# A change to a kernel

A Trainium2 kernel in Tile for eight cores. Each change is traced through the code before it is run; then its result is given, and at the end why.

## The inputs

From the reference program:

~~~python
kernel_name = 'mk_adj_preln_d4_adj_r2_604ab9'
~~~

The reference program's inputs, by name, type and shape, before any split over the cores:

~~~text
x: bfloat16 [4096, 128]
adj: bfloat16 [4096, 4096]
L0_gnn_W: bfloat16 [128, 128]
L0_gnn_b: bfloat16 [128]
L0_gnn_gamma: bfloat16 [128]
L0_gnn_beta: bfloat16 [128]
L1_gnn_W: bfloat16 [128, 128]
L1_gnn_b: bfloat16 [128]
L2_gnn_W: bfloat16 [128, 128]
L2_gnn_B: bfloat16 [128]
L2_gnn_mu: bfloat16 [1]
L2_gnn_sigma: bfloat16 [1]
L3_gnn_weight: bfloat16 [128, 128]
L3_gnn_bias: bfloat16 [128]
~~~

## The kernel

This version passes the check below.

~~~python
from contextlib import ExitStack
import concourse.bass as bass
from concourse import mybir
BF = mybir.dt.bfloat16
F32 = mybir.dt.float32
ACT = mybir.ActivationFunctionType
ALU = mybir.AluOpType
AX = mybir.AxisListType
def input_shard_spec():
    a = ("core_a", "core_b", "hbm")
    return {"x": (a, None), "adj": (a, None)}
def kernel(tc, ins, outs):
    nc = tc.nc
    adj, out = ins["adj"], outs[0]
    G = [list(range(8))]
    with ExitStack() as es:
        pool = es.enter_context(tc.sbuf_pool(name="sb", bufs=1))
        st = es.enter_context(tc.sbuf_pool(name="st", bufs=3))
        ps = es.enter_context(tc.psum_pool(name="ps", bufs=2))
        def T(shape, dt, name, tag=None):
            return pool.tile(shape, dt, name=name, tag=tag or name)
        xn = T([128, 4, 128], BF, "xn")
        nc.sync.dma_start(out=xn[:], in_=ins["x"][:, :].rearrange("(p t) f -> p t f", t=4))
        W = [T([128, 128], BF, n) for n in ["L0_gnn_W", "L1_gnn_W", "L2_gnn_W", "L3_gnn_weight"]]
        nc.scalar.dma_start(out=W[0][:], in_=ins["L0_gnn_W"][:, :])
        b0 = T([128, 128], BF, "b0")
        nc.scalar.dma_start(out=b0[:], in_=bass.AP(ins["L0_gnn_b"], 0, [[0, 128], [1, 128]]))
        nc.scalar.preload_act_table_set("natural_log")
        raw = [[T([128, 1024], BF, f"raw{t}{c}") for c in range(4)] for t in range(4)]
        adjv = adj[:, :].rearrange("(p t) c -> t p c", t=4)
        for t in range(4):
            for c in range(4):
                nc.sync.dma_start(out=raw[t][c][:], in_=adjv[t][:, c * 1024:(c + 1) * 1024])
        B2 = T([128, 128], BF, "B2")
        musg = T([128, 2], BF, "musg")
        cols = T([128, 3], BF, "cols")
        b3 = T([1, 128], BF, "b3")
        for k, n in enumerate(["L1_gnn_W", "L2_gnn_W", "L3_gnn_weight"]):
            nc.gpsimd.dma_start(out=W[k + 1][:], in_=ins[n][:, :])
        nc.gpsimd.dma_start(out=B2[:], in_=bass.AP(ins["L2_gnn_B"], 0, [[0, 128], [1, 128]]))
        nc.gpsimd.dma_start(out=musg[:, 0:1], in_=bass.AP(ins["L2_gnn_mu"], 0, [[0, 128], [1, 1]]))
        nc.gpsimd.dma_start(out=musg[:, 1:2], in_=bass.AP(ins["L2_gnn_sigma"], 0, [[0, 128], [1, 1]]))
        for k, n in enumerate(["L0_gnn_gamma", "L0_gnn_beta", "L1_gnn_b"]):
            nc.gpsimd.dma_start(out=cols[:, k:k + 1], in_=bass.AP(ins[n], 0, [[1, 128], [1, 1]]))
        nc.gpsimd.dma_start(out=b3[:], in_=bass.AP(ins["L3_gnn_bias"], 0, [[128, 1], [1, 128]]))
        pid = nc.vector.partition_id()
        ident = T([128, 128], BF, "ident")
        nc.gpsimd.memset(ident[:], 1.0)
        nc.gpsimd.affine_select(out=ident[:], in_=ident[:], pattern=[[-1, 128]], compare_op=ALU.is_equal,
                                fill=0.0, base=0, channel_multiplier=1)
        ones = T([128, 128], BF, "ones")
        nc.gpsimd.memset(ones[:], 1.0)
        onesf = T([128, 128], F32, "onesf")
        nc.gpsimd.memset(onesf[:], 1.0)
        odiv = T([128, 1], BF, "odiv")
        nc.gpsimd.memset(odiv[:], 1.0 / 128)
        mhalf = T([128, 4], F32, "mhalf")
        nc.gpsimd.memset(mhalf[:], -0.5)
        tiny = T([128, 1], F32, "tiny")
        nc.gpsimd.memset(tiny[:], 1e-12)
        cen = T([128, 128], BF, "cen")
        nc.vector.tensor_scalar(cen[:], ident[:], -1.0 / 128, None, ALU.add)
        nid = T([128, 128], BF, "nid")
        nc.vector.tensor_scalar(nid[:], ident[:], -1.0, 1.0, ALU.mult, ALU.add)
        at = [T([128, 32, 128], BF, f"at{b}") for b in range(4)]
        S = [T([128, 32, 128], BF, f"S{b}") for b in range(4)]
        bnst = T([128, 4, 6], F32, "bnst")
        bnall = T([128, 8, 24], F32, "bnall")
        ev0 = [T([128, 8, 128], BF, f"ev0{q}") for q in range(4)]
        def bcst(cc, s, dst, src):
            inc = cc.remote_dma_broadcast_einops(dst, src, remote_sem=s, repeat="R p f -> S p R f")
            cc.wait_inc(s, inc, acquire=[dst])
        def blk(b):
            return slice(b * 128, (b + 1) * 128)
        xT = T([128, 512], BF, "xT")
        res = [xT]
        def ln_blk(b, Wl, emit):
            xc = ps.tile([128, 128], F32, name="xc", tag="m")
            for k, r in enumerate(res):
                nc.tensor.matmul(xc[:], lhsT=cen[:], rhs=r[:, blk(b)], start=k == 0, stop=k == len(res) - 1)
            xs = st.tile([128, 128], BF, name="xs")
            nc.vector.tensor_copy(xs[:], xc[:])
            sq = st.tile([128, 128], BF, name="sq")
            nc.vector.tensor_tensor(sq[:], xs[:], xs[:], ALU.mult)
            hh = st.tile([128, 128], BF, name="hh")
            nc.vector.tensor_scalar(hh[:], xs[:], 0.0, None, ALU.max)
            pv = ps.tile([128, 1], F32, name="pv", tag="m")
            nc.tensor.matmul(pv[:], lhsT=sq[:], rhs=odiv[:], start=True, stop=True)
            pw = ps.tile([128, 128], F32, name="pw", tag="tp")
            nc.tensor.matmul(pw[:], lhsT=hh[:], rhs=Wl[:], start=True, stop=True)
            rst = st.tile([128, 1], F32, name="rst")
            nc.vector.tensor_scalar(rst[:], pv[:], 1e-5, None, ALU.add)
            nc.gpsimd.tensor_tensor(rst[:], rst[:], mhalf[:, 0:1], ALU.pow)
            emit(pw, rst)
        rsp = T([128, 20], F32, "rsp")
        jd = T([128, 1024], BF, "jd")
        dn = T([128, 4], F32, "dn")
        d3 = T([128, 4], F32, "d3")
        d3m = T([128, 4], F32, "d3m")
        s0n = T([128, 4, 128], F32, "s0n")
        mine0 = [T([128, 128], BF, f"mine0{b}") for b in range(4)]
        dbc = T([128, 512], F32, "dbc")
        y0 = T([128, 512], F32, "y0")
        with tc.collective(replica_groups=G, shared_outs=[e[:] for e in ev0] + [bnall[:]], sems=5) as cc:
            xps = ps.tile([128, 512], BF, name="xps", tag="m")
            for t in range(4):
                nc.tensor.transpose(xps[:, blk(t)], xn[:, t, :], ident[:])
            nc.vector.tensor_copy(xT[:], xps[:])
            for b in range(4):
                ln_blk(b, W[0], lambda pw, rst: nc.vector.scalar_tensor_tensor(
                    s0n[:, b, :], pw[:], rst[:], b0[:], ALU.mult, ALU.add))
            def trans(b):
                for c in range(4):
                    tp = ps.tile([128, 8, 128], BF, name="tp")
                    for k in range(8):
                        rr, q = k // 4, k % 4
                        nc.tensor.transpose(tp[:, k, :], raw[b][c][:, rr * 512 + q:(rr + 1) * 512:4], ident[:])
                    nc.vector.tensor_copy(at[b][:, c * 8:(c + 1) * 8, :], tp[:])
            def rsum(b):
                for c in range(4):
                    o = rsp[:, b * 5 + c:b * 5 + c + 1]
                    src = raw[b][c]
                    if b < 3 and c < 3 or (b == 3 and c == 0):
                        ja = st.tile([128, 1024], BF, name="ja", bufs=1)
                        nc.scalar.activation(ja[:], src[:], ACT.Copy, accum_out=o)
                    else:
                        nc.vector.tensor_scalar(jd[:], src[:], 1.0, None, ALU.mult, ALU.add, accum_out=o)
                rs = st.tile([128, 1], F32, name="rs")
                nc.vector.reduce_sum(rs[:], rsp[:, b * 5:b * 5 + 4], axis=AX.X)
                nc.vector.tensor_scalar(dn[:, b:b + 1], rs[:], 1e-6, None, ALU.add)
                nc.gpsimd.tensor_tensor(dn[:, b:b + 1], dn[:, b:b + 1], mhalf[:, 0:1], ALU.pow)
                nc.vector.tensor_scalar(mine0[b][:], s0n[:, b, :], dn[:, b:b + 1], None, ALU.mult)
                bcst(cc, cc.sems[b], ev0[b][:], mine0[b][:])
                nc.vector.tensor_scalar(d3[:, b:b + 1], rs[:], 1.0, 1e-30, ALU.add, ALU.max)
                nc.vector.tensor_scalar(d3m[:, b:b + 1], rs[:], 1.0, 0.0, ALU.add, ALU.is_gt)
                dg = st.tile([128, 128], F32, name="dg", bufs=2)
                nc.vector.tensor_scalar(dg[:], ident[:], dn[:, b:b + 1], None, ALU.mult)
                dps = ps.tile([128, 128], F32, name="dps", tag="m")
                nc.tensor.matmul(dps[:], lhsT=onesf[:], rhs=dg[:], start=True, stop=True)
                nc.vector.tensor_copy(dbc[:, blk(b)], dps[:])
            acc = [ps.tile([128, 128], F32, name=f"acc{b}", bufs=1) for b in range(4)]
            def unit0(q, b):
                for r in range(8):
                    nc.tensor.matmul(acc[b][:], lhsT=ev0[q][:, r, :], rhs=at[b][:, r * 4 + q, :],
                                     start=q == 0 and r == 0, stop=q == 3 and r == 7)
            trans(0)
            rsum(0)
            trans(1)
            rsum(1)
            unit0(0, 0)
            unit0(0, 1)
            trans(2)
            rsum(2)
            for u in [(1, 0), (1, 1), (0, 2), (1, 2)]:
                unit0(*u)
            trans(3)
            rsum(3)
            for u in [(2, 0), (2, 1), (2, 2), (0, 3), (1, 3), (2, 3), (3, 0), (3, 1), (3, 2), (3, 3)]:
                unit0(*u)
            for b in range(4):
                nc.vector.tensor_tensor(y0[:, blk(b)], acc[b][:], dbc[:, blk(b)], ALU.mult)
                nc.vector.bn_stats(bnst[:, b, :], y0[:, blk(b)])
            bcst(cc, cc.sems[4], bnall[:], bnst[:].rearrange("p a b -> p (a b)"))
        nc.gpsimd.tensor_tensor(d3[:], d3[:], mhalf[:], ALU.pow)
        nc.vector.tensor_tensor(d3[:], d3[:], d3m[:], ALU.mult)
        colf = T([128, 3], F32, "colf")
        nc.vector.tensor_copy(colf[:], cols[:])
        hb1 = T([128, 1], F32, "hb1")
        nc.vector.tensor_scalar(hb1[:], colf[:, 2:3], 0.5, None, ALU.mult)
        msf = T([128, 2], F32, "msf")
        nc.vector.tensor_copy(msf[:], musg[:])
        gc = T([128, 4], F32, "gc")
        nc.vector.reciprocal(gc[:, 0:1], msf[:, 0:1])
        nc.vector.tensor_scalar(gc[:, 1:2], gc[:, 0:1], 2.0, None, ALU.mult)
        nc.vector.tensor_tensor(gc[:, 2:3], msf[:, 1:2], msf[:, 1:2], ALU.mult)
        nc.vector.reciprocal(gc[:, 2:3], gc[:, 2:3])
        nc.vector.tensor_scalar(gc[:, 2:3], gc[:, 2:3], -0.5, None, ALU.mult)
        nc.vector.tensor_tensor(gc[:, 3:4], gc[:, 0:1], gc[:, 0:1], ALU.mult)
        nc.vector.tensor_tensor(gc[:, 3:4], gc[:, 3:4], gc[:, 2:3], ALU.mult)
        ev = [[T([128, 8, 128], BF, f"ev{l}{q}", tag=f"raw{l}{q}") for q in range(4)] for l in range(4)]
        ev.append([T([128, 8, 128], BF, f"ev4{q}", tag=f"ev0{q}") for q in range(4)])
        mine = [[T([128, 128], BF, f"mine{l}{b}") for b in range(4)] for l in range(5)]
        with tc.collective(replica_groups=G, shared_outs=[e[:] for l in ev for e in l], sems=20) as cc:
            def send(l, b):
                bcst(cc, cc.sems[l * 4 + b], ev[l][b][:], mine[l][b][:])
            ORDER = [(0, 0), (0, 1), (1, 0), (1, 1), (2, 0), (2, 1), (0, 2), (1, 2),
                     (3, 0), (3, 1), (2, 2), (3, 2), (0, 3), (1, 3), (2, 3), (3, 3)]
            def agg(l, M, done):
                acc = [ps.tile([128, 128], F32, name=f"acc{b}", bufs=1) for b in range(4)]
                for q, b in ORDER:
                    for r in range(8):
                        nc.tensor.matmul(acc[b][:], lhsT=ev[l][q][:, r, :], rhs=M[b][:, r * 4 + q, :],
                                         start=q == 0 and r == 0, stop=q == 3 and r == 7)
                    if q == 3:
                        done(b, acc[b])
            mv = T([128, 2], F32, "mv")
            nc.vector.bn_aggr(mv[:], bnall[:].rearrange("p a b -> p (a b)"))
            ab = T([128, 2], F32, "ab")
            nc.vector.tensor_scalar(ab[:, 0:1], mv[:, 1:2], 1e-5, None, ALU.add)
            nc.gpsimd.tensor_tensor(ab[:, 0:1], ab[:, 0:1], mhalf[:, 0:1], ALU.pow)
            nc.vector.tensor_tensor(ab[:, 0:1], ab[:, 0:1], colf[:, 0:1], ALU.mult)
            nc.vector.scalar_tensor_tensor(ab[:, 1:2], mv[:, 0:1], ab[:, 0:1], colf[:, 1:2], ALU.mult, ALU.subtract)
            r0 = T([128, 512], BF, "r0")
            res.append(r0)
            def scaled(l, b):
                def emit(pw, rst):
                    nc.vector.tensor_scalar(mine[l][b][:], pw[:], rst[:], None, ALU.mult)
                    send(l, b)
                return emit
            for b in range(4):
                t0 = st.tile([128, 128], F32, name="t0")
                nc.vector.tensor_scalar(t0[:], y0[:, blk(b)], ab[:, 0:1], ab[:, 1:2], ALU.mult, ALU.subtract)
                nc.vector.tensor_scalar(r0[:, blk(b)], t0[:], 0.0, None, ALU.max)
                ln_blk(b, W[1], scaled(0, b))
            def silu(dst, a):
                th = st.tile([128, 128], F32, name="th")
                nc.scalar.activation(th[:], a[:], ACT.Tanh, bias=hb1[:], scale=0.5)
                zb = st.tile([128, 128], F32, name="zb")
                nc.vector.tensor_scalar(zb[:], a[:], colf[:, 2:3], 0.5, ALU.add, ALU.mult)
                nc.vector.scalar_tensor_tensor(dst, th[:], 1.0, zb[:], ALU.add, ALU.mult)
            x1 = T([128, 512], BF, "x1")
            def l1a(b, a):
                silu(x1[:, blk(b)], a)
                pw = ps.tile([128, 128], F32, name="pw", tag="tp")
                nc.tensor.matmul(pw[:], lhsT=x1[:, blk(b)], rhs=W[1][:], start=True, stop=True)
                nc.vector.tensor_copy(mine[1][b][:], pw[:])
                send(1, b)
            agg(0, at, l1a)
            r1 = T([128, 512], BF, "r1")
            res.append(r1)
            def l1b(b, a):
                silu(r1[:, blk(b)], a)
                def emit(pw, rst):
                    nc.vector.scalar_tensor_tensor(mine[2][b][:], pw[:], rst[:], B2[:], ALU.mult, ALU.add)
                    send(2, b)
                ln_blk(b, W[2], emit)
            agg(1, at, l1b)
            for b in range(4):
                Sf = S[b][:].rearrange("p a b -> p (a b)")
                af = at[b][:].rearrange("p a b -> p (a b)")
                nc.vector.tensor_scalar(Sf, af, 0.5, None, ALU.is_lt)
                d = Sf[:, bass.ds(pid * 512 + b * 128, 128)]
                nc.vector.tensor_tensor(d, d, nid[:], ALU.mult)
            CH = 1024
            us = {}
            for b in range(4):
                for c in range(4096 // CH):
                    u = T([128, CH], F32, f"u{b}{c}")
                    us[b, c] = u
                    nc.scalar.activation(u[:], at[b][:].rearrange("p a b -> p (a b)")[:, c * CH:(c + 1) * CH], ACT.Ln, bias=tiny[:])
            for b in range(4):
                for c in range(4096 // CH):
                    u = us[b, c]
                    sl = S[b][:].rearrange("p a b -> p (a b)")[:, c * CH:(c + 1) * CH]
                    nc.scalar.activation(u[:], u[:], ACT.Exp, scale=-1.0)
                    nc.vector.scalar_tensor_tensor(u[:], u[:], gc[:, 1:2], u[:], ALU.subtract, ALU.mult)
                    e = st.tile([128, CH], BF, name="e", bufs=2)
                    nc.scalar.activation(e[:], u[:], ACT.Exp, scale=gc[:, 2:3], bias=gc[:, 3:4])
                    nc.vector.tensor_tensor(sl, sl, e[:], ALU.mult)
            r2 = T([128, 512], BF, "r2")
            res.append(r2)
            def l2(b, a):
                nc.vector.tensor_copy(r2[:, blk(b)], a[:])
                def emit(pw, rst):
                    nc.vector.tensor_scalar(mine[3][b][:], pw[:], rst[:], d3[:, b:b + 1], ALU.mult, ALU.mult)
                    send(3, b)
                ln_blk(b, W[3], emit)
            agg(2, S, l2)
            rn = T([128, 4, 128], F32, "rn")
            for b in range(4):
                pr = ps.tile([128, 128], F32, name="pr", tag="tp")
                for k, r in enumerate(res):
                    nc.tensor.matmul(pr[:], lhsT=r[:, blk(b)], rhs=ident[:], start=k == 0, stop=False)
                nc.tensor.matmul(pr[:], lhsT=ones[0:1, :], rhs=b3[:], start=False, stop=True)
                nc.vector.tensor_copy(rn[:, b, :], pr[:])
            po = [ps.tile([128, 128], F32, name=f"acc{b}", bufs=1) for b in range(4)]
            outv = out[:, :].rearrange("(r p b) f -> b p r f", r=8, b=4, p=128)
            for q, b in ORDER:
                if q == 0:
                    nc.tensor.matmul(po[b][:], lhsT=ident[:], rhs=mine[3][b][:], start=True, stop=False)
                for r in range(8):
                    nc.tensor.matmul(po[b][:], lhsT=at[b][:, r * 4 + q, :], rhs=ev[3][q][:, r, :],
                                     start=False, stop=q == 3 and r == 7)
                if q == 3:
                    nc.vector.scalar_tensor_tensor(mine[4][b][:], po[b][:], d3[:, b:b + 1], rn[:, b, :], ALU.mult, ALU.add)
                    send(4, b)
                    nc.sync.dma_start(out=outv[b], in_=ev[4][b][:])
~~~

## The check

Each version is built for the chip and then run in the instruction-level simulator with its race detector on. The run must end, and the outputs must be finite and agree with the reference within bounds. A version can fail by a data race, a semaphore race, a deadlock, NaN or inf, wrong values, a read of memory that it has not written, or a refusal by the build. The simulator fills memory that was never written with NaN and refuses most reads of bytes that still belong to an earlier tile. Tile gives a tile its slot at its first write; tiles of one tag take their slots in the order in which the code first writes them, while other ready work may be reordered; a deadlock over slots is found when the kernel is built.

## Change 1, to the kernel above

~~~diff
--- before.py
+++ after.py
@@ -25,7 +25,7 @@
         nc.scalar.dma_start(out=W[0][:], in_=ins["L0_gnn_W"][:, :])
         b0 = T([128, 128], BF, "b0")
         nc.scalar.dma_start(out=b0[:], in_=bass.AP(ins["L0_gnn_b"], 0, [[0, 128], [1, 128]]))
-        nc.scalar.preload_act_table_set("natural_log")
+        nc.scalar.preload_act_table_set("natural_log_exp_and_others")
         raw = [[T([128, 1024], BF, f"raw{t}{c}") for c in range(4)] for t in range(4)]
         adjv = adj[:, :].rearrange("(p t) c -> t p c", t=4)
         for t in range(4):
@@ -35,29 +35,29 @@
         musg = T([128, 2], BF, "musg")
         cols = T([128, 3], BF, "cols")
         b3 = T([1, 128], BF, "b3")
+        nc.sync.dma_start(out=musg[:, 0:1], in_=bass.AP(ins["L2_gnn_mu"], 0, [[0, 128], [1, 1]]))
+        nc.sync.dma_start(out=musg[:, 1:2], in_=bass.AP(ins["L2_gnn_sigma"], 0, [[0, 128], [1, 1]]))
+        for k, n in enumerate(["L0_gnn_gamma", "L0_gnn_beta", "L1_gnn_b"]):
+            nc.sync.dma_start(out=cols[:, k:k + 1], in_=bass.AP(ins[n], 0, [[1, 128], [1, 1]]))
         for k, n in enumerate(["L1_gnn_W", "L2_gnn_W", "L3_gnn_weight"]):
-            nc.gpsimd.dma_start(out=W[k + 1][:], in_=ins[n][:, :])
-        nc.gpsimd.dma_start(out=B2[:], in_=bass.AP(ins["L2_gnn_B"], 0, [[0, 128], [1, 128]]))
-        nc.gpsimd.dma_start(out=musg[:, 0:1], in_=bass.AP(ins["L2_gnn_mu"], 0, [[0, 128], [1, 1]]))
-        nc.gpsimd.dma_start(out=musg[:, 1:2], in_=bass.AP(ins["L2_gnn_sigma"], 0, [[0, 128], [1, 1]]))
-        for k, n in enumerate(["L0_gnn_gamma", "L0_gnn_beta", "L1_gnn_b"]):
-            nc.gpsimd.dma_start(out=cols[:, k:k + 1], in_=bass.AP(ins[n], 0, [[1, 128], [1, 1]]))
-        nc.gpsimd.dma_start(out=b3[:], in_=bass.AP(ins["L3_gnn_bias"], 0, [[128, 1], [1, 128]]))
+            nc.sync.dma_start(out=W[k + 1][:], in_=ins[n][:, :])
+        nc.sync.dma_start(out=B2[:], in_=bass.AP(ins["L2_gnn_B"], 0, [[0, 128], [1, 128]]))
+        nc.sync.dma_start(out=b3[:], in_=bass.AP(ins["L3_gnn_bias"], 0, [[128, 1], [1, 128]]))
         pid = nc.vector.partition_id()
         ident = T([128, 128], BF, "ident")
         nc.gpsimd.memset(ident[:], 1.0)
         nc.gpsimd.affine_select(out=ident[:], in_=ident[:], pattern=[[-1, 128]], compare_op=ALU.is_equal,
                                 fill=0.0, base=0, channel_multiplier=1)
-        ones = T([128, 128], BF, "ones")
-        nc.gpsimd.memset(ones[:], 1.0)
-        onesf = T([128, 128], F32, "onesf")
-        nc.gpsimd.memset(onesf[:], 1.0)
         odiv = T([128, 1], BF, "odiv")
         nc.gpsimd.memset(odiv[:], 1.0 / 128)
         mhalf = T([128, 4], F32, "mhalf")
         nc.gpsimd.memset(mhalf[:], -0.5)
         tiny = T([128, 1], F32, "tiny")
         nc.gpsimd.memset(tiny[:], 1e-12)
+        ones = T([128, 128], BF, "ones")
+        nc.gpsimd.memset(ones[:], 1.0)
+        onesf = T([128, 128], F32, "onesf")
+        nc.gpsimd.memset(onesf[:], 1.0)
         cen = T([128, 128], BF, "cen")
         nc.vector.tensor_scalar(cen[:], ident[:], -1.0 / 128, None, ALU.add)
         nid = T([128, 128], BF, "nid")
@@ -72,28 +72,107 @@
             cc.wait_inc(s, inc, acquire=[dst])
         def blk(b):
             return slice(b * 128, (b + 1) * 128)
+        class Plan:
+            now, act, aq, late = 0.0, 0.0, [], []
+        P = Plan()
+        P.aq, P.late = [], []
+        def later(t, fn):
+            P.late.append((t, len(P.late), fn))
+        def flush(t):
+            while True:
+                due = [e for e in P.late if e[0] <= t]
+                if due:
+                    e = min(due)
+                    P.late[P.late.index(e)] = (1e9, e[1], None)
+                    e[2]()
+                    continue
+                if P.aq and max(P.act, P.aq[0][0]()) <= t:
+                    ready, cost, fn = P.aq.pop(0)
+                    P.act = max(P.act, ready()) + cost
+                    fn(P.act)
+                    continue
+                break
+        def step(dt):
+            P.now += dt
+            flush(P.now)
         xT = T([128, 512], BF, "xT")
         res = [xT]
-        def ln_blk(b, Wl, emit):
-            xc = ps.tile([128, 128], F32, name="xc", tag="m")
-            for k, r in enumerate(res):
-                nc.tensor.matmul(xc[:], lhsT=cen[:], rhs=r[:, blk(b)], start=k == 0, stop=k == len(res) - 1)
+        def ln_blk(b, Wl, emit, gap=0.53):
+            lnp = ps.tile([128, 512], F32, name="lnp", tag="m")
             xs = st.tile([128, 128], BF, name="xs")
-            nc.vector.tensor_copy(xs[:], xc[:])
             sq = st.tile([128, 128], BF, name="sq")
-            nc.vector.tensor_tensor(sq[:], xs[:], xs[:], ALU.mult)
             hh = st.tile([128, 128], BF, name="hh")
-            nc.vector.tensor_scalar(hh[:], xs[:], 0.0, None, ALU.max)
-            pv = ps.tile([128, 1], F32, name="pv", tag="m")
-            nc.tensor.matmul(pv[:], lhsT=sq[:], rhs=odiv[:], start=True, stop=True)
-            pw = ps.tile([128, 128], F32, name="pw", tag="tp")
-            nc.tensor.matmul(pw[:], lhsT=hh[:], rhs=Wl[:], start=True, stop=True)
             rst = st.tile([128, 1], F32, name="rst")
-            nc.vector.tensor_scalar(rst[:], pv[:], 1e-5, None, ALU.add)
-            nc.gpsimd.tensor_tensor(rst[:], rst[:], mhalf[:, 0:1], ALU.pow)
-            emit(pw, rst)
-        rsp = T([128, 20], F32, "rsp")
-        jd = T([128, 1024], BF, "jd")
+            rr = list(res)
+            def one():
+                for k, r in enumerate(rr):
+                    nc.tensor.matmul(lnp[:, 0:128], lhsT=cen[:], rhs=r[:, blk(b)], start=k == 0, stop=k == len(rr) - 1)
+                nc.vector.tensor_copy(xs[:], lnp[:, 0:128])
+                nc.vector.tensor_tensor(sq[:], xs[:], xs[:], ALU.mult)
+                nc.vector.tensor_scalar(hh[:], xs[:], 0.0, None, ALU.max)
+            def two():
+                nc.tensor.matmul(lnp[:, 256:257], lhsT=sq[:], rhs=odiv[:], start=True, stop=True)
+                nc.tensor.matmul(lnp[:, 128:256], lhsT=hh[:], rhs=Wl[:], start=True, stop=True)
+                nc.vector.tensor_scalar(rst[:], lnp[:, 256:257], 1e-5, None, ALU.add)
+                nc.gpsimd.tensor_tensor(rst[:], rst[:], mhalf[:, 0:1], ALU.pow)
+            def three():
+                emit(lnp[:, 128:256], rst)
+            return one, two, three
+        es.enter_context(tc.manual_schedule(engines={mybir.EngineType.PE, mybir.EngineType.DVE,
+                                                     mybir.EngineType.Activation, mybir.EngineType.Pool}))
+        colf = T([128, 3], F32, "colf")
+        hb1 = T([128, 1], F32, "hb1")
+        msf = T([128, 2], F32, "msf")
+        gc = T([128, 4], F32, "gc")
+        def consts():
+            nc.vector.tensor_copy(colf[:], cols[:])
+            nc.vector.tensor_scalar(hb1[:], colf[:, 2:3], 0.5, None, ALU.mult)
+            nc.vector.tensor_copy(msf[:], musg[:])
+            nc.vector.reciprocal(gc[:, 0:1], msf[:, 0:1])
+            nc.vector.tensor_scalar(gc[:, 1:2], gc[:, 0:1], 2.0, None, ALU.mult)
+            nc.vector.tensor_tensor(gc[:, 2:3], msf[:, 1:2], msf[:, 1:2], ALU.mult)
+            nc.vector.reciprocal(gc[:, 2:3], gc[:, 2:3])
+            nc.vector.tensor_scalar(gc[:, 2:3], gc[:, 2:3], -0.5, None, ALU.mult)
+            nc.vector.tensor_tensor(gc[:, 3:4], gc[:, 0:1], gc[:, 0:1], ALU.mult)
+            nc.vector.tensor_tensor(gc[:, 3:4], gc[:, 3:4], gc[:, 2:3], ALU.mult)
+        u = [T([128, 4096], F32, f"u{b}") for b in range(4)]
+        flat = [[m[b][:].rearrange("p a b -> p (a b)") for b in range(4)] for m in (at, S)]
+        def mask(b):
+            nc.vector.tensor_scalar(flat[1][b], flat[0][b], 0.5, None, ALU.is_lt)
+            d = flat[1][b][:, bass.ds(pid * 512 + b * 128, 128)]
+            nc.vector.tensor_tensor(d, d, nid[:], ALU.mult)
+        def lnop(b, h):
+            sl = slice(h * 2048, (h + 1) * 2048)
+            nc.scalar.activation(u[b][:, sl], flat[0][b][:, sl], ACT.Ln, bias=tiny[:])
+        CH = 1024
+        NCH = 4096 // CH
+        qdone = {}
+        def uop(k):
+            b, c = divmod(k, NCH)
+            x = u[b][:, c * CH:(c + 1) * CH]
+            def q():
+                nc.vector.scalar_tensor_tensor(x, x, gc[:, 1:2], x, ALU.subtract, ALU.mult)
+            def fn(t):
+                nc.scalar.activation(x, x, ACT.Exp, scale=-1.0)
+                qdone[k] = t + 1.6
+                later(t + 0.2, q)
+            return (lambda: 0.0), 0.95, fn
+        def eop(k):
+            b, c = divmod(k, NCH)
+            x = u[b][:, c * CH:(c + 1) * CH]
+            def fn(t):
+                e = st.tile([128, CH], BF, name="e", bufs=3)
+                nc.scalar.activation(e[:], x, ACT.Exp, scale=gc[:, 2:3], bias=gc[:, 3:4])
+                def mul():
+                    s = flat[1][b][:, c * CH:(c + 1) * CH]
+                    if k % 4 == 3:
+                        nc.vector.tensor_tensor(s, s, e[:], ALU.mult)
+                    else:
+                        for h in range(2):
+                            hs = slice(h * CH // 2, (h + 1) * CH // 2)
+                            nc.gpsimd.tensor_tensor(s[:, hs], s[:, hs], e[:, hs], ALU.mult)
+                later(t + 0.2, mul)
+            return (lambda: qdone.get(k, 1e8)), 1.13, fn
         dn = T([128, 4], F32, "dn")
         d3 = T([128, 4], F32, "d3")
         d3m = T([128, 4], F32, "d3m")
@@ -106,77 +185,139 @@
             for t in range(4):
                 nc.tensor.transpose(xps[:, blk(t)], xn[:, t, :], ident[:])
             nc.vector.tensor_copy(xT[:], xps[:])
-            for b in range(4):
-                ln_blk(b, W[0], lambda pw, rst: nc.vector.scalar_tensor_tensor(
-                    s0n[:, b, :], pw[:], rst[:], b0[:], ALU.mult, ALU.add))
-            def trans(b):
-                for c in range(4):
-                    tp = ps.tile([128, 8, 128], BF, name="tp")
-                    for k in range(8):
-                        rr, q = k // 4, k % 4
-                        nc.tensor.transpose(tp[:, k, :], raw[b][c][:, rr * 512 + q:(rr + 1) * 512:4], ident[:])
-                    nc.vector.tensor_copy(at[b][:, c * 8:(c + 1) * 8, :], tp[:])
+            lx = ps.tile([128, 512], F32, name="lnp", tag="m")
+            nc.tensor.matmul(lx[:], lhsT=cen[:], rhs=xT[:], start=True, stop=True)
+            xs0 = T([128, 512], BF, "xs0")
+            sq0 = T([128, 512], BF, "sq0")
+            hh0 = T([128, 512], BF, "hh0")
+            rst0 = T([128, 4], F32, "rst0")
+            nc.vector.tensor_copy(xs0[:], lx[:])
+            nc.vector.tensor_tensor(sq0[:], xs0[:], xs0[:], ALU.mult)
+            nc.vector.tensor_scalar(hh0[:], xs0[:], 0.0, None, ALU.max)
+            def tchunk(b, c):
+                tp = ps.tile([128, 8, 128], BF, name="tp")
+                for k in range(8):
+                    rr, q = k // 4, k % 4
+                    nc.tensor.transpose(tp[:, k, :], raw[b][c][:, rr * 512 + q:(rr + 1) * 512:4], ident[:])
+                nc.vector.tensor_copy(at[b][:, c * 8:(c + 1) * 8, :], tp[:])
+            rsps = {}
+            def rchunk(b, c):
+                if c == 0:
+                    rsps[b] = ps.tile([128, 512], F32, name="rsps", tag="m")
+                for k in range(c * 8, c * 8 + 8):
+                    nc.tensor.matmul(rsps[b][:, 0:1], lhsT=at[b][:, k, :], rhs=ones[:, 0:1], start=k == 0, stop=k == 31)
             def rsum(b):
-                for c in range(4):
-                    o = rsp[:, b * 5 + c:b * 5 + c + 1]
-                    src = raw[b][c]
-                    if b < 3 and c < 3 or (b == 3 and c == 0):
-                        ja = st.tile([128, 1024], BF, name="ja", bufs=1)
-                        nc.scalar.activation(ja[:], src[:], ACT.Copy, accum_out=o)
-                    else:
-                        nc.vector.tensor_scalar(jd[:], src[:], 1.0, None, ALU.mult, ALU.add, accum_out=o)
-                rs = st.tile([128, 1], F32, name="rs")
-                nc.vector.reduce_sum(rs[:], rsp[:, b * 5:b * 5 + 4], axis=AX.X)
-                nc.vector.tensor_scalar(dn[:, b:b + 1], rs[:], 1e-6, None, ALU.add)
+                rs = rsps[b][:, 0:1]
+                nc.vector.tensor_scalar(dn[:, b:b + 1], rs, 1e-6, None, ALU.add)
                 nc.gpsimd.tensor_tensor(dn[:, b:b + 1], dn[:, b:b + 1], mhalf[:, 0:1], ALU.pow)
+                nc.vector.tensor_scalar(d3[:, b:b + 1], rs, 1.0, 1e-30, ALU.add, ALU.max)
+                nc.vector.tensor_scalar(d3m[:, b:b + 1], rs, 1.0, 0.0, ALU.add, ALU.is_gt)
+            def rsend(b):
                 nc.vector.tensor_scalar(mine0[b][:], s0n[:, b, :], dn[:, b:b + 1], None, ALU.mult)
                 bcst(cc, cc.sems[b], ev0[b][:], mine0[b][:])
-                nc.vector.tensor_scalar(d3[:, b:b + 1], rs[:], 1.0, 1e-30, ALU.add, ALU.max)
-                nc.vector.tensor_scalar(d3m[:, b:b + 1], rs[:], 1.0, 0.0, ALU.add, ALU.is_gt)
+            def rdbc(b):
                 dg = st.tile([128, 128], F32, name="dg", bufs=2)
                 nc.vector.tensor_scalar(dg[:], ident[:], dn[:, b:b + 1], None, ALU.mult)
-                dps = ps.tile([128, 128], F32, name="dps", tag="m")
-                nc.tensor.matmul(dps[:], lhsT=onesf[:], rhs=dg[:], start=True, stop=True)
-                nc.vector.tensor_copy(dbc[:, blk(b)], dps[:])
+                nc.tensor.matmul(rsps[b][:, 128:256], lhsT=onesf[:], rhs=dg[:], start=True, stop=True)
+                nc.vector.tensor_copy(dbc[:, blk(b)], rsps[b][:, 128:256])
             acc = [ps.tile([128, 128], F32, name=f"acc{b}", bufs=1) for b in range(4)]
             def unit0(q, b):
                 for r in range(8):
                     nc.tensor.matmul(acc[b][:], lhsT=ev0[q][:, r, :], rhs=at[b][:, r * 4 + q, :],
                                      start=q == 0 and r == 0, stop=q == 3 and r == 7)
-            trans(0)
+            def lnh(b, h):
+                P.act = max(P.act, 7.5 + 3.3 * b + 1.6 * h) + 1.9
+                lnop(b, h)
+            tchunk(0, 0)
+            pv0 = ps.tile([128, 512], F32, name="lnp", tag="m")
+            for b in range(4):
+                nc.tensor.matmul(pv0[:, b:b + 1], lhsT=sq0[:, blk(b)], rhs=odiv[:], start=True, stop=True)
+            nc.vector.tensor_scalar(rst0[:], pv0[:, 0:4], 1e-5, None, ALU.add)
+            nc.gpsimd.tensor_tensor(rst0[:], rst0[:], mhalf[:], ALU.pow)
+            pw0 = ps.tile([128, 512], F32, name="lnp", tag="m")
+            for b in range(4):
+                nc.tensor.matmul(pw0[:, blk(b)], lhsT=hh0[:, blk(b)], rhs=W[0][:], start=True, stop=True)
+            tchunk(0, 1)
+            lnh(0, 0)
+            for b in range(4):
+                nc.vector.scalar_tensor_tensor(s0n[:, b, :], pw0[:, blk(b)], rst0[:, b:b + 1], b0[:], ALU.mult, ALU.add)
+            rchunk(0, 0)
+            tchunk(0, 2)
+            rchunk(0, 1)
+            tchunk(0, 3)
+            lnh(0, 1)
+            rchunk(0, 2)
+            tchunk(1, 0)
+            rchunk(0, 3)
             rsum(0)
-            trans(1)
+            tchunk(1, 1)
+            lnh(1, 0)
+            rsend(0)
+            rchunk(1, 0)
+            tchunk(1, 2)
+            rdbc(0)
+            rchunk(1, 1)
+            tchunk(1, 3)
+            lnh(1, 1)
+            rchunk(1, 2)
+            unit0(0, 0)
+            tchunk(2, 0)
+            rchunk(1, 3)
             rsum(1)
-            unit0(0, 0)
             unit0(0, 1)
-            trans(2)
+            tchunk(2, 1)
+            lnh(2, 0)
+            rsend(1)
+            rchunk(2, 0)
+            tchunk(2, 2)
+            rdbc(1)
+            rchunk(2, 1)
+            unit0(1, 0)
+            tchunk(2, 3)
+            lnh(2, 1)
+            rchunk(2, 2)
+            unit0(1, 1)
+            tchunk(3, 0)
+            rchunk(2, 3)
             rsum(2)
-            for u in [(1, 0), (1, 1), (0, 2), (1, 2)]:
-                unit0(*u)
-            trans(3)
+            unit0(0, 2)
+            tchunk(3, 1)
+            lnh(3, 0)
+            rsend(2)
+            rchunk(3, 0)
+            unit0(1, 2)
+            tchunk(3, 2)
+            rdbc(2)
+            rchunk(3, 1)
+            tchunk(3, 3)
+            lnh(3, 1)
+            rchunk(3, 2)
+            rchunk(3, 3)
             rsum(3)
-            for u in [(2, 0), (2, 1), (2, 2), (0, 3), (1, 3), (2, 3), (3, 0), (3, 1), (3, 2), (3, 3)]:
-                unit0(*u)
-            for b in range(4):
+            consts()
+            for e in [(0, 3), (1, 3)]:
+                unit0(*e)
+            rsend(3)
+            rdbc(3)
+            for e in [(2, 0), (2, 1), (2, 2), (2, 3)]:
+                unit0(*e)
+            nc.gpsimd.tensor_tensor(d3[:], d3[:], mhalf[:], ALU.pow)
+            nc.vector.tensor_tensor(d3[:], d3[:], d3m[:], ALU.mult)
+            mask(0)
+            mask(1)
+            for b in range(4):
+                unit0(3, b)
                 nc.vector.tensor_tensor(y0[:, blk(b)], acc[b][:], dbc[:, blk(b)], ALU.mult)
                 nc.vector.bn_stats(bnst[:, b, :], y0[:, blk(b)])
             bcst(cc, cc.sems[4], bnall[:], bnst[:].rearrange("p a b -> p (a b)"))
-        nc.gpsimd.tensor_tensor(d3[:], d3[:], mhalf[:], ALU.pow)
-        nc.vector.tensor_tensor(d3[:], d3[:], d3m[:], ALU.mult)
-        colf = T([128, 3], F32, "colf")
-        nc.vector.tensor_copy(colf[:], cols[:])
-        hb1 = T([128, 1], F32, "hb1")
-        nc.vector.tensor_scalar(hb1[:], colf[:, 2:3], 0.5, None, ALU.mult)
-        msf = T([128, 2], F32, "msf")
-        nc.vector.tensor_copy(msf[:], musg[:])
-        gc = T([128, 4], F32, "gc")
-        nc.vector.reciprocal(gc[:, 0:1], msf[:, 0:1])
-        nc.vector.tensor_scalar(gc[:, 1:2], gc[:, 0:1], 2.0, None, ALU.mult)
-        nc.vector.tensor_tensor(gc[:, 2:3], msf[:, 1:2], msf[:, 1:2], ALU.mult)
-        nc.vector.reciprocal(gc[:, 2:3], gc[:, 2:3])
-        nc.vector.tensor_scalar(gc[:, 2:3], gc[:, 2:3], -0.5, None, ALU.mult)
-        nc.vector.tensor_tensor(gc[:, 3:4], gc[:, 0:1], gc[:, 0:1], ALU.mult)
-        nc.vector.tensor_tensor(gc[:, 3:4], gc[:, 3:4], gc[:, 2:3], ALU.mult)
+        P.aq.append(uop(0))
+        for k in range(4 * NCH):
+            if k + 1 < 4 * NCH:
+                P.aq.append(uop(k + 1))
+            P.aq.append(eop(k))
+        mask(2)
+        P.now = 24.5
+        later(32.0, lambda: mask(3))
         ev = [[T([128, 8, 128], BF, f"ev{l}{q}", tag=f"raw{l}{q}") for q in range(4)] for l in range(4)]
         ev.append([T([128, 8, 128], BF, f"ev4{q}", tag=f"ev0{q}") for q in range(4)])
         mine = [[T([128, 128], BF, f"mine{l}{b}") for b in range(4)] for l in range(5)]
@@ -185,12 +326,14 @@
                 bcst(cc, cc.sems[l * 4 + b], ev[l][b][:], mine[l][b][:])
             ORDER = [(0, 0), (0, 1), (1, 0), (1, 1), (2, 0), (2, 1), (0, 2), (1, 2),
                      (3, 0), (3, 1), (2, 2), (3, 2), (0, 3), (1, 3), (2, 3), (3, 3)]
+            UNIT = 0.53
             def agg(l, M, done):
                 acc = [ps.tile([128, 128], F32, name=f"acc{b}", bufs=1) for b in range(4)]
                 for q, b in ORDER:
                     for r in range(8):
                         nc.tensor.matmul(acc[b][:], lhsT=ev[l][q][:, r, :], rhs=M[b][:, r * 4 + q, :],
                                          start=q == 0 and r == 0, stop=q == 3 and r == 7)
+                    step(UNIT)
                     if q == 3:
                         done(b, acc[b])
             mv = T([128, 2], F32, "mv")
@@ -200,79 +343,78 @@
             nc.gpsimd.tensor_tensor(ab[:, 0:1], ab[:, 0:1], mhalf[:, 0:1], ALU.pow)
             nc.vector.tensor_tensor(ab[:, 0:1], ab[:, 0:1], colf[:, 0:1], ALU.mult)
             nc.vector.scalar_tensor_tensor(ab[:, 1:2], mv[:, 0:1], ab[:, 0:1], colf[:, 1:2], ALU.mult, ALU.subtract)
+            flush(P.now)
             r0 = T([128, 512], BF, "r0")
             res.append(r0)
             def scaled(l, b):
                 def emit(pw, rst):
-                    nc.vector.tensor_scalar(mine[l][b][:], pw[:], rst[:], None, ALU.mult)
+                    nc.vector.tensor_scalar(mine[l][b][:], pw, rst[:], None, ALU.mult)
                     send(l, b)
                 return emit
+            parts = []
             for b in range(4):
                 t0 = st.tile([128, 128], F32, name="t0")
                 nc.vector.tensor_scalar(t0[:], y0[:, blk(b)], ab[:, 0:1], ab[:, 1:2], ALU.mult, ALU.subtract)
                 nc.vector.tensor_scalar(r0[:, blk(b)], t0[:], 0.0, None, ALU.max)
-                ln_blk(b, W[1], scaled(0, b))
+                parts.append(ln_blk(b, W[1], scaled(0, b)))
+                parts[b][0]()
+                step(0.9)
+                if b >= 1:
+                    parts[b - 1][1]()
+                    parts[b - 1][2]()
+            step(0.3)
+            parts[3][1]()
+            parts[3][2]()
+            step(1.5)
             def silu(dst, a):
                 th = st.tile([128, 128], F32, name="th")
                 nc.scalar.activation(th[:], a[:], ACT.Tanh, bias=hb1[:], scale=0.5)
+                P.act += 0.25
                 zb = st.tile([128, 128], F32, name="zb")
                 nc.vector.tensor_scalar(zb[:], a[:], colf[:, 2:3], 0.5, ALU.add, ALU.mult)
                 nc.vector.scalar_tensor_tensor(dst, th[:], 1.0, zb[:], ALU.add, ALU.mult)
             x1 = T([128, 512], BF, "x1")
             def l1a(b, a):
                 silu(x1[:, blk(b)], a)
-                pw = ps.tile([128, 128], F32, name="pw", tag="tp")
-                nc.tensor.matmul(pw[:], lhsT=x1[:, blk(b)], rhs=W[1][:], start=True, stop=True)
-                nc.vector.tensor_copy(mine[1][b][:], pw[:])
-                send(1, b)
+                def rest():
+                    pw = ps.tile([128, 128], F32, name="pw", tag="tp")
+                    nc.tensor.matmul(pw[:], lhsT=x1[:, blk(b)], rhs=W[1][:], start=True, stop=True)
+                    nc.vector.tensor_copy(mine[1][b][:], pw[:])
+                    send(1, b)
+                later(P.now + 1.0, rest)
             agg(0, at, l1a)
             r1 = T([128, 512], BF, "r1")
             res.append(r1)
+            def chain(b, Wl, emit, t):
+                one, two, three = ln_blk(b, Wl, emit)
+                later(t, one)
+                later(t + 0.5, two)
+                later(t + 1.5, three)
             def l1b(b, a):
                 silu(r1[:, blk(b)], a)
                 def emit(pw, rst):
-                    nc.vector.scalar_tensor_tensor(mine[2][b][:], pw[:], rst[:], B2[:], ALU.mult, ALU.add)
+                    nc.vector.scalar_tensor_tensor(mine[2][b][:], pw, rst[:], B2[:], ALU.mult, ALU.add)
                     send(2, b)
-                ln_blk(b, W[2], emit)
+                chain(b, W[2], emit, P.now + 1.0)
             agg(1, at, l1b)
-            for b in range(4):
-                Sf = S[b][:].rearrange("p a b -> p (a b)")
-                af = at[b][:].rearrange("p a b -> p (a b)")
-                nc.vector.tensor_scalar(Sf, af, 0.5, None, ALU.is_lt)
-                d = Sf[:, bass.ds(pid * 512 + b * 128, 128)]
-                nc.vector.tensor_tensor(d, d, nid[:], ALU.mult)
-            CH = 1024
-            us = {}
-            for b in range(4):
-                for c in range(4096 // CH):
-                    u = T([128, CH], F32, f"u{b}{c}")
-                    us[b, c] = u
-                    nc.scalar.activation(u[:], at[b][:].rearrange("p a b -> p (a b)")[:, c * CH:(c + 1) * CH], ACT.Ln, bias=tiny[:])
-            for b in range(4):
-                for c in range(4096 // CH):
-                    u = us[b, c]
-                    sl = S[b][:].rearrange("p a b -> p (a b)")[:, c * CH:(c + 1) * CH]
-                    nc.scalar.activation(u[:], u[:], ACT.Exp, scale=-1.0)
-                    nc.vector.scalar_tensor_tensor(u[:], u[:], gc[:, 1:2], u[:], ALU.subtract, ALU.mult)
-                    e = st.tile([128, CH], BF, name="e", bufs=2)
-                    nc.scalar.activation(e[:], u[:], ACT.Exp, scale=gc[:, 2:3], bias=gc[:, 3:4])
-                    nc.vector.tensor_tensor(sl, sl, e[:], ALU.mult)
             r2 = T([128, 512], BF, "r2")
             res.append(r2)
             def l2(b, a):
                 nc.vector.tensor_copy(r2[:, blk(b)], a[:])
                 def emit(pw, rst):
-                    nc.vector.tensor_scalar(mine[3][b][:], pw[:], rst[:], d3[:, b:b + 1], ALU.mult, ALU.mult)
+                    nc.vector.tensor_scalar(mine[3][b][:], pw, rst[:], d3[:, b:b + 1], ALU.mult, ALU.mult)
                     send(3, b)
-                ln_blk(b, W[3], emit)
+                chain(b, W[3], emit, P.now + 0.5)
             agg(2, S, l2)
             rn = T([128, 4, 128], F32, "rn")
-            for b in range(4):
+            def resid(b):
                 pr = ps.tile([128, 128], F32, name="pr", tag="tp")
                 for k, r in enumerate(res):
                     nc.tensor.matmul(pr[:], lhsT=r[:, blk(b)], rhs=ident[:], start=k == 0, stop=False)
                 nc.tensor.matmul(pr[:], lhsT=ones[0:1, :], rhs=b3[:], start=False, stop=True)
                 nc.vector.tensor_copy(rn[:, b, :], pr[:])
+            for b in range(4):
+                later(P.now + 2.0 + 0.5 * b, lambda b=b: resid(b))
             po = [ps.tile([128, 128], F32, name=f"acc{b}", bufs=1) for b in range(4)]
             outv = out[:, :].rearrange("(r p b) f -> b p r f", r=8, b=4, p=128)
             for q, b in ORDER:
@@ -281,7 +423,9 @@
                 for r in range(8):
                     nc.tensor.matmul(po[b][:], lhsT=at[b][:, r * 4 + q, :], rhs=ev[3][q][:, r, :],
                                      start=False, stop=q == 3 and r == 7)
+                step(UNIT)
                 if q == 3:
                     nc.vector.scalar_tensor_tensor(mine[4][b][:], po[b][:], d3[:, b:b + 1], rn[:, b, :], ALU.mult, ALU.add)
                     send(4, b)
                     nc.sync.dma_start(out=outv[b], in_=ev[4][b][:])
+            flush(1e7)
~~~

### Trace

1. The diff, hunk by hunk.
   - The activation table preload gets a new set name.
   - The small loads move from the gpsimd queue to sync, and the memsets are reordered.
   - `Plan`, `later`, `flush` and `step` are added. They decide when deferred instructions are traced.
   - `ln_blk` becomes three closures over one PSUM tile `lnp` (tag `m`). `rsp` and `jd` go.
   - `manual_schedule` covers PE, DVE, Activation and Pool.
   - `colf`, `hb1`, `msf` and `gc` move up. `u` becomes four [128,4096] F32 tiles, and `e` gets `bufs=3`.
   - The first collective adds `xs0`, `sq0`, `hh0` and `rst0`. Row sums move to PE in `rsps` (tag `m`), so `ja` and `rs` go.
   - The second collective steps the plan once per unit. The mask, Exp and S work is queued, and the later matmul chains and `resid` are deferred.

2. Table and loads. The Trainium skill lists `natural_log_exp_and_others` as a set holding both exp and ln. The moved loads keep their shapes and do not cast, so HWDGE may carry them. `odiv`, `mhalf` and `tiny` are still filled before their readers.

3. PSUM. Tags `acc0` to `acc3` take four banks, and `m` and `tp` take two each, eight in all. `lnp` and `rsps` are 512 F32, which is 2048 bytes or one bank.
   - In the first collective the `m` order is `xps`, `lx`, `pv0`, `pw0`, `rsps[0]` to `rsps[3]`. `rdbc(0)` precedes `rchunk(2, 0)` and `rdbc(1)` precedes `rchunk(3, 0)`, so no more than two are live.
   - The column 0 sum ends with `stop=k == 31` before `rdbc` starts columns 128:256. A cleared written-bit therefore breaks no open group.

4. Deferred LN chains in `agg(1)`. Call block 0's finish T; blocks 1, 2 and 3 finish at T+0.53, T+1.59 and T+3.71. `three` of block 0 is due at T+2.5 and `one` of block 2 at T+2.59, so two `m` slots suffice. In `agg(2)` the same pair is due at T+2.0 and T+2.09, and `min(due)` keeps that order within one flush.

5. Are sends traced before their readers?
   - `agg(1)` sends block 3 of layer 2 at +2.5, after five units of `agg(2)`. The first q=3 unit is index 8.
   - In `agg(2)`, `mine[3][2]` is due 2.0 after index 11, and four units give 2.12. `mine[3][3]` is traced after four units of the final loop, before (0,3) at index 12.
   - `resid(0)` is due at +2.0 and its reader comes after nine units, at 4.77. `resid(3)` is due at +3.5, with its reader last.

   The order of these lines closes the question.

6. Is the queued S work traced before `agg(2, S, l2)`? `lnh` leaves `P.act` at 9.4, 11.3, 13.2, 15.1, 17.0, 18.9, 20.8 and 22.7.
   - At 24.5, `uop(0)` takes it to 23.65 and `uop(1)` to 24.6. `eop(0)` starts at 25.25 and ends at 26.38.
   - Each later pair costs 0.95+1.13=2.08, so `eop(k)` ends at 26.38+2.08k. The eight `P.act += 0.25` add 2.0 by the end of `agg(1)`.
   - `P.now` reaches 29.9 before `agg(0)`, 38.38 after it and 46.86 after `agg(1)`.
   - Unit (0,2) of `agg(2)` is traced at 50.04. The `mul` of k=11 is due at 26.38+22.88+2.0+0.2=51.46.
   - Unit (0,3) is traced at 53.22. The `mul` calls of k=12 and k=13 are due at 53.54 and 55.62, and k=14 and 15 come later still.

   The matmuls of `S[2]` and `S[3]` read all 32 slices (`r * 4 + q`). They therefore take the bare mask where the Gaussian product belongs. `flush(1e7)` comes after every layer. Tile orders accesses as traced, so this is a fixed wrong result and no race. It takes effect only if the build succeeds.

7. Space, first estimate. `u` keeps 64 KiB, while `e` grows and `xs0`, `sq0` and `hh0` are new, so the total is close to 208 KiB and needs bytes. Tiles are padded to 32 bytes per partition. `mine0` carries names `mine00` to `mine03`, the tags of `mine[0]`, so it counts once.

8. Bytes per partition.
   - `raw`, `at` and `S` 98304, `u` 65536, `ev0` 8192: 172032.
   - `xn`, `W`, `b0`, `B2`, `musg`, `cols`, `b3`: 2880, giving 174912.
   - `ident`, `ones`, `cen`, `nid`, `onesf`, `odiv`, `mhalf`, `tiny`: 1632, giving 176544.
   - `bnst`, `bnall`, `xT`, `colf`, `hb1`, `msf`, `gc`, `dn`, `d3`, `d3m`: 2112, giving 178656.
   - `s0n`, all `mine`, `dbc`, `y0`: 11264, giving 189920.
   - `xs0`, `sq0`, `hh0`, `rst0`, `mv`, `ab`: 3168, giving 193088.
   - `r0`, `x1`, `r1`, `r2`, `rn`: 6144, giving 199232.
   - `st`: `xs`, `sq`, `hh` 2304, `rst` 96, `t0`, `th`, `zb` 4608, `dg` 1024, `e` 6144, together 14176, giving 213408.

9. The limit. The Trainium skill gives 224 KiB active less 16 KiB of DMA scratch, about 208 KiB, or 212992 bytes. The new total is 416 bytes over.
   - The earlier version is 213408 less 5152 (`xs0`, `sq0`, `hh0`, `rst0`, the third `e`) plus 4288 (`rsp`, `jd`, `ja`, `rs`). That is 212544, which fits by 448.
   - Without padding the new small tiles shrink by about 412 bytes, and the sum is still about four bytes over.
   - Moving loads off gpsimd is not shown to release the scratch.

10. Remaining places. The Pool multiply of `s[:, hs]` and `e[:, hs]` touches SBUF only. `mask(3)` is due at 32.0, before k=12. `rsend(0)` to `rsend(3)` each precede the units that read their broadcasts, so no cycle shows on PE.

11. Weighing. Two faults stand. The build meets the space total first, with 213408 bytes against 212992. The margin is thin and the limit is stated as approximate. Should the allocator accept it, the unfinished S of step 6 gives wrong values on every schedule. The forecast is a refusal for lack of SBUF space, with wrong values as the alternative.

Verdict before the run: the build refuses it (chance of passing: 4 in 100).

### Result

The version was refused by the build.

~~~text
ValueError: Not enough space for pool "st" with 13.84375 kb per partition, max_allocated=0 in MemoryType.SB. There was 13.28125 kb per partition left
Pool allocated at kernel.py:24
~~~

## Trying a fix

Steps 8 and 9 found this: pool `st` needs 13.84375 kb, the 14176 bytes of step 8; 13.28125 kb, 13600 bytes, is left, so 576 are missing. Retagging `xs0`, `sq0` and `hh0` keeps three `e` buffers. Step 6's unfinished `S` also needs a gate before its readers.

~~~diff
--- before.py
+++ after.py
@@ -148,4 +148,5 @@
         NCH = 4096 // CH
         qdone = {}
+        muls = []
         def uop(k):
             b, c = divmod(k, NCH)
@@ -165,4 +166,5 @@
                 nc.scalar.activation(e[:], x, ACT.Exp, scale=gc[:, 2:3], bias=gc[:, 3:4])
                 def mul():
+                    muls.append(k)
                     s = flat[1][b][:, c * CH:(c + 1) * CH]
                     if k % 4 == 3:
@@ -188,7 +190,7 @@
             lx = ps.tile([128, 512], F32, name="lnp", tag="m")
             nc.tensor.matmul(lx[:], lhsT=cen[:], rhs=xT[:], start=True, stop=True)
-            xs0 = T([128, 512], BF, "xs0")
-            sq0 = T([128, 512], BF, "sq0")
-            hh0 = T([128, 512], BF, "hh0")
+            xs0 = T([128, 512], BF, "xs0", tag="x1")
+            sq0 = T([128, 512], BF, "sq0", tag="r1")
+            hh0 = T([128, 512], BF, "hh0", tag="r2")
             rst0 = T([128, 4], F32, "rst0")
             nc.vector.tensor_copy(xs0[:], lx[:])
@@ -331,4 +333,6 @@
                 acc = [ps.tile([128, 128], F32, name=f"acc{b}", bufs=1) for b in range(4)]
                 for q, b in ORDER:
+                    while M is S and q == 0 and len(muls) < (b + 1) * NCH:
+                        step(0.1)
                     for r in range(8):
                         nc.tensor.matmul(acc[b][:], lhsT=ev[l][q][:, r, :], rhs=M[b][:, r * 4 + q, :],
~~~

Sharing three tags frees 3072 bytes against 576 missing. The early tiles have their last reads in the first collective, long before `x1`, `r1` and `r2` are written. The gate traces every multiply of `S[b]` before its first matmul, and small steps keep the deferred LN chains in due order. The multiplies do not wait for those matmuls, so no cycle should arise. A slot deadlock or race hidden by the space refusal remains the main risk. Chance of passing: 77 in 100.

The patched version passed the check.

The run confirms that the version with both patches builds and passes in the simulator; it was not run on a chip. The retagging cures the refusal and gives up no buffer of `e`, only separate space for three early tiles. One retag would free 1024 bytes, more than the 576 that were missing. The gate mends step 6's order, but no run tested it alone, so neither its need nor its effect is proven separately.

## Why change 1 failed

The rule that decides is that a pool's padded bytes per partition must fit what the pools before it leave. It comes from the message, with the Trainium skill's usable 208 KiB as the frame. The tiles of pool `sb` add up to 199232 bytes, which leaves 13760 of it; another 160 bytes have no printed owner. Before the change the total was 864 bytes smaller, and 288 were spare if the same 160 were taken.

For the order of step 6 the rule is that Tile orders accesses as they are traced, so a multiply traced after a matmul cannot reach it. Before the change, all `S` work was written before `agg(2, S, l2)`.

On a chip. The build refuses this version, so no program exists and nothing reaches a chip.

The trace in hindsight. The forecast of a refusal was right, and steps 8 and 9 decided it.

Step 9, "416 bytes over": the message gives 576. Its "fits by 448" becomes 288 if the same 160 bytes were taken. Its "new small tiles" is wrong: the 412 bytes are the padding of all small tiles, of which only `rst0` is new. The result settles the doubt over padding.

Step 1, "The mask, Exp and S work is queued", is too broad: of the masks only `mask(3)` goes through `later`, while `mask(0)`, `mask(1)` and `mask(2)` are traced directly, before the second collective.

Step 6, "They therefore take the bare mask", is too broad. For `S[2]` only chunk k=11 is late, and only for units (0,2) and (1,2). Unit (1,3), traced at 53.75, already has k=12. Its formula `26.38+2.08k` does not hold for k=15, since no `uop` is queued between `eop(14)` and `eop(15)`: `eop(15)` ends 1.60 after `eop(14)`, and its multiply is still too late. The second fault itself recounts correctly. No run showed it: the refusal came first, and the patched version holds the units back until `len(muls)` reaches `(b + 1) * NCH`.

To carry over. When a change to a nearly full SBUF trades scratch tiles for new ones or raises `bufs`, add every tag in padded bytes, and treat a margin of a few hundred bytes under the limit as open until the build decides, since it may hold bytes that the code does not show.
